# A change to a kernel

A Trainium2 kernel in raw Bass for eight cores. Each change is traced through the code before it is run; then its result is given, and at the end why.

## The inputs

From the reference program:

~~~python
kernel_name = 'mk_sandwich_d1_jaxref_1024_01be95'
def setup_inputs(seed: int = 0):
    np.random.seed(seed)
    _w = jnp.asarray
    def _L0_attn_setup():
        import jax, jax.numpy as jnp
        import numpy as np
        key = jax.random.key(seed)
        k1, k2, k3 = jax.random.split(key, 3)
        N, S, D = (8, 2048, 1024)
        x = jax.random.normal(k1, (N, S, D), dtype=jnp.float32)
        std = np.sqrt(2.0 / D).astype(np.float32)
        w_lhs = jax.random.normal(k2, (1, 1, D), dtype=jnp.float32) * std
        w_rhs = jax.random.normal(k3, (1, 1, D), dtype=jnp.float32) * std
        return {'x': x, 'w_lhs': w_lhs, 'w_rhs': w_rhs}
    _L0_attn_in = _L0_attn_setup()
    def _L0_ffn_setup():
        import jax, jax.numpy as jnp
        import numpy as np
        N_EXPERTS = 8
        TOP_K = 2
        D_MODEL = 1024
        HIDDEN = 4096
        ROUTED_H = 1024
        BATCH, SEQ = (2, 4096)
        key = jax.random.key(seed)
        ks = jax.random.split(key, 8)
        std = 0.02
        return {'x': jax.random.normal(ks[0], (BATCH, SEQ, D_MODEL), dtype=jnp.float32), 'w12': std * jax.random.normal(ks[1], (N_EXPERTS, 2 * ROUTED_H, D_MODEL), dtype=jnp.float32), 'w3': std * jax.random.normal(ks[2], (N_EXPERTS, D_MODEL, ROUTED_H), dtype=jnp.float32), 'shared_w1': std * jax.random.normal(ks[3], (HIDDEN, D_MODEL), dtype=jnp.float32), 'shared_w2': std * jax.random.normal(ks[4], (HIDDEN, D_MODEL), dtype=jnp.float32), 'shared_w3': std * jax.random.normal(ks[5], (D_MODEL, HIDDEN), dtype=jnp.float32), 'router_w': std * jax.random.normal(ks[6], (N_EXPERTS, D_MODEL), dtype=jnp.float32), 'expert_bias': jnp.zeros((N_EXPERTS,), dtype=jnp.float32)}
    _L0_ffn_in = _L0_ffn_setup()
    _d = {
        "L0_attn_x": _L0_attn_in["x"],
        "L0_attn_w_lhs": _L0_attn_in["w_lhs"],
        "L0_attn_w_rhs": _L0_attn_in["w_rhs"],
        "L0_ffn_w12": _L0_ffn_in["w12"],
        "L0_ffn_w3": _L0_ffn_in["w3"],
        "L0_ffn_shared_w1": _L0_ffn_in["shared_w1"],
        "L0_ffn_shared_w2": _L0_ffn_in["shared_w2"],
        "L0_ffn_shared_w3": _L0_ffn_in["shared_w3"],
        "L0_ffn_router_w": _L0_ffn_in["router_w"],
        "L0_ffn_expert_bias": _L0_ffn_in["expert_bias"],
    }
    _x0 = _d["L0_attn_x"]
    _d["L0_attn_x"] = jax.random.normal(jax.random.fold_in(jax.random.key(seed), 1), (8, 2048, 1024), dtype=_x0.dtype)
    del _x0
    return _d
~~~

## The kernel

This version passes the check below. Parts that the changes do not touch are left out, as marked.

~~~python
import numpy as np
import concourse.bass as bass
import concourse.mybir as mybir
from concourse.bass_utils import run_bass_kernel_spmd
F32 = mybir.dt.float32
BF16 = mybir.dt.bfloat16
I32 = mybir.dt.int32
U32 = mybir.dt.uint32
AX = mybir.AxisListType.X
ALU = mybir.AluOpType
ACT = mybir.ActivationFunctionType
P = 128
D = 1024
NCD = D // P
H_SH = 4096
NEXP = 8
RH = 1024
EPS = 1e-5
# ... lines 19 to 28 stand in the diff
        if name == set_name:
            return idx
    raise KeyError(set_name)
def build_program():
    QB = 512
    NQB = T // QB
    QT_PER_B = QB // P
    nc = bass.Bass("TRN2", target_bir_lowering=False)
    x_d = nc.dram_tensor("x", [T, D], F32, kind="ExternalInput").ap()
    wl_d = nc.dram_tensor("wl", [P, NCD], F32, kind="ExternalInput").ap()
    wr_d = nc.dram_tensor("wr", [P, NCD], F32, kind="ExternalInput").ap()
    ws_d = [nc.dram_tensor(f"ws{u}", [P, n * 3 * KB], F32, kind="ExternalInput").ap()
# ... lines 41 to 51 stand in the diff
    SB_BASE = nc.lookup_mloc(_arena).addr
    def sb_at(name, shape, dtype, off):
        fb = int(np.prod(shape[1:])) * mybir.dt.size(dtype)
        assert 0 <= off and off + fb <= ARENA_B, (name, off)
        return nc.alloc_sbuf_tensor_at(name, shape, dtype, offset=SB_BASE + off)
    a_fm = sb_at("afm", [P, NCD, T], BF16, 0)
    n1_fm = sb_at("n1fm", [P, NCD, T], BF16, 32 * KB)
    n1_tm = [sb_at(f"n1tm{i}", [P, D], BF16, (68 + 2 * i) * KB) for i in range(NT)]
    P_T = [sb_at(f"pt{b}", [P, NT, QB], BF16, (100 + 16 * b) * KB) for b in range(NQB)]
    x_off = [164, 168, 172, 192, 148, 152, 156, 160]
    x_r = [sb_at(f"xr{b}", [P, D], F32, o * KB) for b, o in enumerate(x_off)]
    sq = [sb_at(f"sq{b}", [P, NCD, P], BF16, (176 + 2 * b) * KB) for b in range(2)]
    zrow = sb_at("zrow", [P, D], BF16, 180 * KB)
    lnb = [sb_at(f"lnb{b}", [1, 512], F32, o * KB) for b, o in enumerate((182, 188))]
    negb_row = sb_at("negb", [1, T], BF16, 184 * KB)
# ... lines 67 to 73 stand in the diff
    s_w12 = [[s_all[b][n - 2][:, 0:2 * n, :].rearrange("p (n k) (c q) -> p n k c q", k=2, q=P)
              for n in (2, 3)] for b in range(2)]
    s_w3 = [[s_all[b][n - 2][:, 2 * n:3 * n, :] for n in (2, 3)] for b in range(2)]
    e_all = [sb_at(f"eall_{h}", [P, 12, KB], BF16, e_off[h]) for h in range(2)]
    e_w12 = [e_all[h][:, 0:8, :].rearrange("p (k c2) (c1 q) -> p k (c2 c1) q", k=2, q=512) for h in range(2)]
    e_w3 = [e_all[h][:, 8:12, :] for h in range(2)]
    acc = [sb_at(f"acc{i}", [P, D], F32, (116 + 4 * i) * KB) for i in range(NT)]
    xT = sb_at("xT", [P, NCD, P], BF16, 180 * KB)
    xst = sb_at("xst", [P, D], BF16, 182 * KB)
    G = sb_at("G", [P, D], BF16, 184 * KB)
    GT = sb_at("GT", [P, NCD, P], BF16, 186 * KB)
# ... lines 85 to 100 stand in the diff
    osb = [sb_at(f"osb{b}", [P, D], F32, (108 + 4 * b) * KB) for b in range(2)]
    pp = 196 * KB
    def sb_seq(name, shape, dtype):
        nonlocal pp
        t = sb_at(name, shape, dtype, pp)
        fb = int(np.prod(shape[1:])) * mybir.dt.size(dtype)
        pp += (fb + 63) // 64 * 64
        return t
    wlv = sb_seq("wlv", [P, NCD], F32)
# ... lines 110 to 115 stand in the diff
    pp = 202 * KB
    mhalf = sb_seq("mhalf", [P, 1], F32)
    onesb = sb_seq("onesb", [P, P], BF16)
# ... lines 119 to 142 stand in the diff
            self.gs = []
        def alloc(self, name, shape, dtype=F32):
            g = nc.psum_tensor(name, shape, dtype)
            h = g.__enter__()
            self.gs.append(g)
# ... lines 148 to 159 left out
    avp = [phC.alloc(f"avp{b}", [P, D], F32) for b in range(2)]
    denp = [phC.alloc(f"denp{b}", [P, 1], F32) for b in range(2)]
    logit = phC.alloc("logit", [P, 512], F32)
    tp2 = phC.alloc("tp2", [P, NCD, P], BF16)
# ... lines 164 to 166 left out
    ob = [phD.alloc(f"ob{i}", [P, 512], F32) for i in range(4)]
# ... lines 168 to 173 left out
    phE.close()
    sem_guards = []
    def mksem(name):
        g = nc.semaphore(name)
# ... lines 178 to 190 stand in the diff
    def inc(s, n=1):
        cnt[_sem_name[id(s)]] += n
        return cnt[_sem_name[id(s)]]
    def cur(s):
        return cnt[_sem_name[id(s)]]
    ops = {"sync": [], "gpsimd": [], "tensor": [], "scalar": [], "vector": []}
    def E(eng, fn, drain=False):
        ops[eng].append((fn, drain))
    def W(eng, s, v):
        E(eng, lambda e, s=s, v=v: e.wait_ge(s, v))
    def dma(eng, out_ap, in_ap, s):
        v = inc(s, 16)
        E(eng, lambda e, o=out_ap, i=in_ap, ss=s: e.dma_start(out=o, in_=i).then_inc(ss, 16))
# ... lines 204 to 210 stand in the diff
    TBL_LNEXP = _act_table_idx(nc, "natural_log_exp_and_others")
    TBL_SIG = _act_table_idx(nc, "sigmoid_and_others")
    TBL_SILU = _act_table_idx(nc, "silu_and_others")
    def load_table(idx):
        E("scalar", lambda e, idx=idx: e.add_instruction(
            mybir.InstLoadActFuncSet(name=nc.get_next_instruction_name(),
                                     act_func_set_id=idx, ins=[], outs=[])))
    load_table(TBL_LNEXP)
    waited = {}
    def wt(eng, tok):
        if tok is None:
            return
        if tok[0] == "dec":
            E(eng, lambda e: e.wait_ge(S[tok[1]], tok[2]).then_inc(S[tok[1]], -tok[2]))
        elif tok[0] == "peek":
            W(eng, S[tok[1]], tok[2])
        elif waited.get((eng, tok[0]), 0) < tok[1]:
            waited[(eng, tok[0])] = tok[1]
            W(eng, S[tok[0]], tok[1])
    def put(eng, fn, sem, drain=False):
        v = inc(S[sem])
        E(eng, lambda e: fn(e).then_inc(S[sem], 1), drain)
        return (sem, v)
    def give(eng, fn, sem):
        E(eng, lambda e: fn(e).then_inc(S[sem], 1))
    def credit(eng, sem, n=1):
        E(eng, lambda e: e.sem_inc(S[sem], n))
    def mm(out, lhsT, rhs, start, stop):
        return lambda e: e.matmul(out, lhsT, rhs, start=start, stop=stop, skip_group_check=True)
    def load(eng, out, in_, sem):
        return (sem, dma(eng, out, in_, S[sem]))
    def load_s_unit(u):
        n = S_UNITS[u]
        sl = u % 2
        dma("gpsimd", s_all[sl][n - 2][:, 0:2 * n, :],
            ws_d[u][:, 0:n * 2 * KB].rearrange("p (a b) -> p a b", b=KB), S[f"ws{sl}"])
        dma("gpsimd", s_all[sl][n - 2][:, 2 * n:3 * n, :],
            ws_d[u][:, n * 2 * KB:n * 3 * KB].rearrange("p (a b) -> p a b", b=KB), S[f"ws{sl}"])
        s_loaded[u] = (f"ws{sl}", cur(S[f"ws{sl}"]))
    def load_e_half(k, h):
        for q in range(3):
            dma("gpsimd", e_all[h][:, 4 * q:4 * q + 4, :],
                we_d[2 * k + h, :, 4 * q * KB:(4 * q + 4) * KB].rearrange("p (a b) -> p a b", b=KB),
                S[f"we{h}"])
        e_loaded[(k, h)] = (f"we{h}", cur(S[f"we{h}"]))
    s_loaded, e_loaded = {}, {}
    def V(fn, drain=True):
        E("vector", fn, drain)
    NXB = len(x_r)
    x_free, x_tok = {}, {}
    def x_load(n, buf):
        wt("sync", x_free.get(buf))
        x_tok[n] = load("sync", x_r[buf][:], x_tiled[n % NT], f"xl{buf}")
    load_table(TBL_LNEXP)
    for i in range(2):
        x_load(i, i)
    for t_, o_ in ((wlv, wl_d[:, :]), (wrv, wr_d[:, :])):
# ... lines 268 to 274 stand in the diff
        cg_tok = load("gpsimd", t_, o_, "s_cg")
    E("vector", lambda e: e.memset(mhalf[:], -0.5))
    E("vector", lambda e: e.memset(tinyv[:], 1e-30))
    E("vector", lambda e: e.memset(zrow[:], 0.0))
    z_tok = put("vector", lambda e: e.memset(zf[:], 0.0), "dve")
    wt("gpsimd", z_tok)
    wt("scalar", z_tok)
    wt("tensor", cg_tok)
    def moments(src, i, mv_):
        b = i % 2
        V(lambda e: e.bn_stats(bns[b][:, 0:6], src[:, 0:512]), False)
        V(lambda e: e.bn_stats(bns[b][:, 6:12], src[:, 512:1024]))
        V(lambda e: e.bn_aggr(mv_[:, 2 * i:2 * i + 2], bns[b][:]))
# ... lines 288 to 296 left out
    def tile(i):
        return slice(i * P, (i + 1) * P)
# ... lines 299 to 338 left out
    def ln1_bound(i):
# ... lines 340 to 352 left out
        row = lnb[blk % 2]
        brow_free[blk] = put("scalar", lambda e: e.activation(
            row[:], brow[blk % 2][:], ACT.Ln, bias=tinyv[0:1, :]), "act", drain=True)
# ... lines 356 to 379 left out
    for s in range(NT + 3):
# ... lines 381 to 394 left out
            if i % QT_PER_B == QT_PER_B - 1:
                ready += [(i // QT_PER_B, it) for it in range(i + 1)]
        for _ in range(2):
# ... lines 398 to 416 stand in the diff
        wt("tensor", exp_tok[b if g == 0 else NQB - 1])
        wt("tensor", y_free.get(g - 2))
        wt("tensor", brow_free[NQB - 1])
        for it in range(NT):
            p = P_T[b][:, it, s * P:(s + 1) * P]
            for h in range(2):
                E("tensor", mm(avp[o][:, h * 512:(h + 1) * 512], p, n1_tm[it][:, h * 512:(h + 1) * 512],
                               it == 0, it == NT - 1))
            f = mm(denp[o][:], p, onesb[:, 0:1], it == 0, it == NT - 1)
            if it == NT - 1:
                av_tok[g] = put("tensor", f, "pe")
            else:
                E("tensor", f)
    def y1(g):
        o = g % 2
        s = slice(g, g + 1)
        wt("vector", av_tok[g])
        V(lambda e: e.tensor_copy(den[:, s], denp[o][:]), False)
        moments(avp[o], g, mvy)
        V(lambda e: e.scalar_tensor_tensor(d2y[:, s], den[:, s], float(EPS), den[:, s], ALU.mult, ALU.mult))
        t = put("vector", lambda e: e.tensor_add(vey[:, s], d2y[:, s], mvy[:, 2 * g + 1:2 * g + 2]), "dve")
        ry_tok[g] = rsqrt(g, ry, vey, t)
    def y2(g):
# ... lines 440 to 442 left out
        wt("vector", x2_tok.get(g - 2))
        wt("vector", n2a_tok.get(g - 2))
        wt("vector", ry_tok[g])
        y_free[g] = x_free[g % 4] = put("vector", lambda e: e.scalar_tensor_tensor(
            x2t[o][:], avp[o][:], ry[:, s], x_r[g % 4][:], ALU.mult, ALU.add), "dve")
        V(lambda e: e.tensor_scalar(
            shift[:, s], mvy[:, 2 * g:2 * g + 1], ry[:, s], -1.0, ALU.mult, ALU.mult))
        moments(x2t[o], g, mv2)
        t = put("vector", lambda e: e.tensor_scalar(
            ve2[:, s], mv2[:, 2 * g + 1:2 * g + 2], float(EPS), None, ALU.add), "dve")
        r2_tok[g] = rsqrt(g, r2, ve2, t)
        wt("sync", y_free[g])
        x2_tok[g] = load("sync", x2s_tiled[g], x2t[o][:], f"x2{o}")
        if g + 4 < NT:
            x_load(NT + g + 4, g % 4)
    def n2a(g):
        o = g % 2
        s = slice(g, g + 1)
        wt("vector", r2_tok[g])
# ... lines 462 to 478 stand in the diff
                E("tensor", f)
        wt("vector", tp2_tok[g])
# ... lines 481 to 492 stand in the diff
    load_s_unit(0)
# ... lines 494 to 499 stand in the diff
        if g >= 1:
            n2a(g - 1)
        if g >= 3:
            logits(g - 3)
# ... lines 504 to 509 stand in the diff
            n2a(NT - 1)
            logits(NT - 3)
        n2t(g)
        if g == NT - 1:
            logits(NT - 2)
            logits(NT - 1)
    wt("gpsimd", av_tok[NT - 1])
    load_e_half(0, 0)
    BT, BX = 2, 3
    pair_free = [y_free[NT - 2], y_free[NT - 1]]
    bank_free = [None] * 4
# ... lines 521 to 525 left out
    state = {}
    s_done, e_done = {}, {}
    rel = []
    hooks = []
    post = {"u": None}
    def p1(u, tb, j, mid=None):
# ... lines 532 to 564 left out
        last_p1[0] = toks[1]
# ... lines 566 to 569 left out
    last_p1 = [None]
# ... lines 571 to 602 left out
    def load_regs(eng, lo_ap, hi_ap):
        wt(eng, state["tab"])
        lo, hi = regs[eng]
        E(eng, lambda e: e.reg_load(lo, lo_ap))
        E(eng, lambda e: e.reg_load(hi, hi_ap))
    def loop(eng, body):
# ... lines 609 to 613 left out
        lo, hi = regs[eng]
        def f(e):
            with e.If_lt(lo, hi):
                with e.Fori(lo, hi) as i:
                    i.min_val, i.max_val = 0, 38
                    reg["i"] = i
                    for fn, dr in inner:
                        fn(e)
                        if dr:
                            e.drain()
# ... lines 624 to 680 left out
    def expert(k, pending):
# ... lines 682 to 728 left out
        bank_free[0], bank_free[1] = ("dec", "cr_of", 1), None
        bank_free[BT], bank_free[BX] = None, ("peek", "cr_xT", 1)
# ... lines 731 to 734 left out
        dve_T()
    def expert_end(k):
        e_S2()
# ... lines 738 to 873 stand in the diff
        if i == 0:
            wt("gpsimd", e_done[(NEXP - 1, "act")])
            wt("gpsimd", ("peek", "cr_ys", 16))
            wt("gpsimd", e_done[NEXP - 1])
        wt("gpsimd", yg_free.get(b))
        for k in range(2):
# ... lines 880 to 886 stand in the diff
        if i % 2 == 0:
            wt("vector", yg_tok[i])
            V(lambda e: e.drain(), False)
            for k in range(2):
                yg_free[b] = put("vector", lambda e, k=k: e.scalar_tensor_tensor(
                    acc[i][:], yg[b][k][:], gt[k][:, i:i + 1], acc[i][:], ALU.mult, ALU.add), "dve", drain=True)
            return
        wt("scalar", yg_tok[i])
        for k in range(2):
            t = put("scalar", lambda e, k=k: e.activation(
                yg[b][k][:], yg[b][k][:], ACT.Copy, scale=gt[k][:, i:i + 1]), "act")
        wt("gpsimd", t)
        t = put("gpsimd", lambda e: e.tensor_tensor(yg[b][0][:], yg[b][0][:], yg[b][1][:], ALU.add), "pool")
        late.append((i, b, t))
    late = []
    def combine_late():
        if late:
            i, b, t = late.pop(0)
            wt("vector", t)
            V(lambda e: e.drain(), False)
            yg_free[b] = put("vector", lambda e: e.tensor_add(acc[i][:], acc[i][:], yg[b][0][:]), "dve", drain=True)
# ... lines 908 to 910 left out
        def f():
            combine_late()
            if i < NT:
                combine(i)
                if i % 2 == 0 and i + 3 < NT:
                    gather(i + 3)
        return f
    def final_stats(i):
        b = i % 2
        a = acc[i]
        V(lambda e: e.drain(), False)
# ... lines 922 to 927 left out
        state[("rstd", i)] = put("gpsimd", lambda e: e.tensor_tensor(
            rstd[:, i:i + 1], vpe[:, i:i + 1], mhalf[:], ALU.pow), "pool")
# ... lines 930 to 938 left out
    def final_out(i):
        b = i % 2
        wt("vector", state[("rstd", i)])
        V(lambda e: e.tensor_scalar(nmr[:, i:i + 1], mv[:, 2 * i:2 * i + 1], -1.0, None, ALU.mult))
        t = put("vector", lambda e: e.scalar_tensor_tensor(
            nmr[:, i:i + 1], nmr[:, i:i + 1], rstd[:, i:i + 1], shift[:, i:i + 1], ALU.mult, ALU.add), "dve")
        wt("scalar", t)
        wt("scalar", state.get(("out", i - 2)))
        t = put("scalar", lambda e: e.activation(osb[b][:], acc[i][:], ACT.Identity,
                                                 bias=nmr[:, i:i + 1], scale=rstd[:, i:i + 1]), "act")
        wt("gpsimd", t)
        wt("gpsimd", state[("x2", i)])
        state[("add", i)] = put("gpsimd", lambda e: e.tensor_tensor(
            osb[b][:], osb[b][:], x2r[i % NX2][:], ALU.add), "pool")
        wt("sync", state[("add", i)])
        state[("out", i)] = load("sync", out_tiled[i, :, :], osb[b][:], f"os{b}")
        if i + NX2 < NT:
            x2_load(i + NX2)
    pending = None
    for u in range(NSU):
# ... lines 959 to 966 stand in the diff
                tok = p1(u, tb, j, None if k is None else expert_mid)
                if before_e0:
                    dve_X()
                if k is not None:
                    expert_end(k)
                    if k + 1 < NEXP:
                        state["next_e"] = k + 1
                elif state.get("next_e") is not None:
                    k = state.pop("next_e")
                    wt("gpsimd", e_done[k - 1])
                    load_e_half(k, 0)
                    load_e_half(k, 1)
# ... lines 979 to 985 stand in the diff
                        x2_load(i)
                    hooks += [combine_hook(i) for i in range(NT + 1)]
            def pend(u=u, tb=tb, b=b, tok=tok):
                t = p2(u, tb, b, tok)
                if tb == 3:
                    s_done[u] = t
                    if u + 2 < NSU:
                        wt("gpsimd", t)
                        load_s_unit(u + 2)
            pending = pend
# ... lines 996 to 1003 stand in the diff
        wt("sync", state[("out", i)])
    with nc.Block() as block:
        def emit(eng, name):
            for f, dr in ops[name]:
                f(eng)
                if dr:
                    eng.drain()
        @block.sync
        def _(eng):
            emit(eng, "sync")
        @block.gpsimd
        def _(eng):
            emit(eng, "gpsimd")
        @block.tensor
        def _(eng):
            emit(eng, "tensor")
        @block.scalar
        def _(eng):
            emit(eng, "scalar")
        @block.vector
# ... lines 1024 to 1031 left out
    return np.ascontiguousarray(np.concatenate([a, b], axis=1))
def _prep_inputs(L0_attn_x, L0_attn_w_lhs, L0_attn_w_rhs, L0_ffn_w12, L0_ffn_w3,
                 L0_ffn_shared_w1, L0_ffn_shared_w2, L0_ffn_shared_w3,
                 L0_ffn_router_w, L0_ffn_expert_bias):
    f = lambda a: np.asarray(a, dtype=np.float32)
# ... lines 1037 to 1041 left out
    for u, n in enumerate(S_UNITS):
        s = slice(h, h + n * P)
        shared[f"ws{u}"] = _tiles(np.stack([w1[s], w2[s]]), w3s[:, s], n)
        h += n * P
    we = np.empty((2 * NEXP, P, 12 * KB), np.float32)
    for e in range(NEXP):
        for hf in range(2):
            s = slice(hf * 512, (hf + 1) * 512)
            a = np.stack([w12[e, :RH][s], w12[e, RH:][s]]).reshape(2, 512, NCD, P).transpose(3, 0, 2, 1)
            b = w3[e][:, s].T.reshape(4, P, D).transpose(1, 0, 2)
            we[2 * e + hf, :, :8 * KB] = a.reshape(P, 8 * KB)
            we[2 * e + hf, :, 8 * KB:] = b.reshape(P, 4 * KB)
# ... lines 1054 to 1065 stand in the diff
                        "rwt": rwt, "cst": cst, **shared})
    return in_maps
def kernel(L0_attn_x, L0_attn_w_lhs, L0_attn_w_rhs, L0_ffn_w12, L0_ffn_w3,
           L0_ffn_shared_w1, L0_ffn_shared_w2, L0_ffn_shared_w3,
           L0_ffn_router_w, L0_ffn_expert_bias):
    in_maps = _prep_inputs(L0_attn_x, L0_attn_w_lhs, L0_attn_w_rhs, L0_ffn_w12,
                           L0_ffn_w3, L0_ffn_shared_w1, L0_ffn_shared_w2,
                           L0_ffn_shared_w3, L0_ffn_router_w, L0_ffn_expert_bias)
    nc = build_program()
    res = run_bass_kernel_spmd(nc, in_maps, core_ids=list(range(len(in_maps))))
    return np.stack([np.asarray(r["out"], dtype=np.float32) for r in res.results])
~~~

## The check

Each version is built for the chip and then run in the instruction-level simulator with its race detector on. The run must end, and the outputs must be finite and agree with the reference within bounds. A version can fail by a data race, a semaphore race, a deadlock, NaN or inf, wrong values, a read of memory that it has not written, or a refusal by the build. The simulator fills memory that was never written with NaN and refuses most reads of bytes that still belong to an earlier tile. The race detector takes semaphore waits and drains, with what follows from them, as order. Queue order serves between TensorE's matmuls and transposes, except in the row-tile case below; on another engine it does not order a compute instruction's write after an earlier compute instruction's read, whatever the distance. It also counts as data races, when nothing orders them, two engines on one PSUM bank and 32-partition quadrant, reads included; two matmuls from different row tiles of one tiling mode into one bank and quadrant; and two Pool instructions in which different Q7 cores both read or both write the same 16 partitions, the cores being counted from each operand's start partition. A wait on an engine's compute instruction covers its earlier compute instructions. Most reads of SBUF or PSUM bytes last written under another tensor's name are refused, padding included.

## Change 1, to the kernel above

~~~diff
--- before.py
+++ after.py
@@ -19,10 +19,14 @@
 KB = 1024
 NT = 16
 T = NT * P
-S_UNITS = [2, 3, 3, 3, 3, 3, 3, 3, 3, 3, 3]
+S_UNITS = [3, 3, 3, 3, 3, 3, 3, 3, 3, 2, 3]
 NSU = len(S_UNITS)
 assert sum(S_UNITS) * P == H_SH
-XS_BLOCKS = 42
+NB = 16
+XS_BLOCKS = NEXP * NB + 2
+YS_BLOCKS = 40
+NR = 4
+NCST = 2 * NR * NEXP + NB + NEXP
 def _act_table_idx(nc, set_name):
     from concourse.hw_specs import get_activation_tables
     for idx, name in enumerate(get_activation_tables(nc.m.arch).keys()):
@@ -41,11 +45,10 @@
             for u, n in enumerate(S_UNITS)]
     we_d = nc.dram_tensor("we", [2 * NEXP, P, 12 * KB], F32, kind="ExternalInput").ap()
     rwt_d = nc.dram_tensor("rwt", [P, NCD * NEXP], F32, kind="ExternalInput").ap()
-    cst_d = nc.dram_tensor("cst", [P, 6 * P], F32, kind="ExternalInput").ap()
+    cst_d = nc.dram_tensor("cst", [P, 3 * P + NCST], F32, kind="ExternalInput").ap()
     x2s_d = nc.dram_tensor("x2s", [T, D], F32, kind="Internal").ap()
-    n2d_d = nc.dram_tensor("n2d", [T, D], BF16, kind="Internal").ap()
     xs_d = nc.dram_tensor("xs", [XS_BLOCKS * P, D], BF16, kind="Internal").ap()
-    ys_d = nc.dram_tensor("ys", [XS_BLOCKS * P, D], F32, kind="Internal").ap()
+    ys_d = nc.dram_tensor("ys", [YS_BLOCKS * P, D], F32, kind="Internal").ap()
     out_d = nc.dram_tensor("out", [T, D], F32, kind="ExternalOutput").ap()
     ARENA_B = 207 * KB
     _arena = nc.alloc_sbuf_tensor("arena0", [P, ARENA_B], mybir.dt.uint8)
@@ -67,7 +70,8 @@
     n2_t = sb_at("n2fm", [P, NCD, T], BF16, 0)
     n2_fm = [n2_t[:, c, :] for c in range(NCD)]
     x2t = [sb_at(f"x2t{b}", [P, D], F32, (176 + 4 * b) * KB) for b in range(2)]
-    n2tm = [sb_at(f"n2tm{b}", [P, D], BF16, (184 + 2 * b) * KB) for b in range(2)]
+    n2_off = [64, 66, 184, 186] + [100 + 2 * b for b in range(8)]
+    n2tm = [sb_at(f"n2tm{b}", [P, D], BF16, o * KB) for b, o in enumerate(n2_off)]
     s_off = [32 * KB, 50 * KB]
     e_off = [68 * KB, 92 * KB]
     s_all = [[sb_at(f"sall_{b}_{n}", [P, n * 3, KB], BF16, s_off[b]) for n in (2, 3)] for b in range(2)]
@@ -85,16 +89,7 @@
     sg = [sb_at(f"sg{b}", [P, 512], F32, (188 + 2 * b) * KB) for b in range(2)]
     ysb = sb_at("ysb", [P, D], F32, 192 * KB)
     SG = [[sb_at(f"SG{b}_{j}", [P, 512], BF16, (196 + 3 * b + j) * KB) for j in range(3)] for b in range(2)]
-    NSTG = 5
-    stg = [sb_at(f"stg{i}", [P, D], BF16, o * KB) for i, o in enumerate((180, 184, 186, 192, 194))]
-    rr = iter(range(16))
-    def rt(name, dtype=F32, n=P):
-        return sb_at(name, [P, n], dtype, 108 * KB + next(rr) * 512)
-    sc, vsc, mx8, ix8, ixf, E1, E2, tmp, prod, M = (
-        rt("sc"), rt("vsc"), rt("mx8"), rt("ix8", U32), rt("ixf"), rt("E1"), rt("E2"),
-        rt("tmp"), rt("prod"), rt("M", BF16))
-    cnt8, nb8, inc8, st8, one8, s12 = (rt("cnt8", n=8), rt("nb8", n=8), rt("inc8", n=8), rt("st8", n=8),
-                                       rt("one8", n=8), rt("s12", n=NT))
+    rprod, rhot = (sb_at(n, [P, P], F32, (192 * KB + i * 512)) for i, n in enumerate(("rprod", "rhot")))
     yg = [[sb_at(f"yg{b}_{k}", [P, D], F32, (68 + 8 * b + 4 * k) * KB) for k in range(2)] for b in range(3)]
     NX2 = 4
     x2r = [sb_at(f"x2r{b}", [P, D], F32, (92 + 4 * b) * KB) for b in range(NX2)]
@@ -110,6 +105,7 @@
     wrv = sb_seq("wrv", [P, NCD], F32)
     wprod = sb_seq("wprod", [P, NCD], F32)
     tinyv = sb_seq("tinyv", [P, 1], F32)
+    zf = sb_seq("zf", [P, P], F32)
     mv1 = sb_seq("mv1", [P, 2 * NT], F32)
     ve1, r1, nm1 = (sb_seq(n, [P, NT], F32) for n in ("ve1", "r1", "nm1"))
     assert pp <= 202 * KB
@@ -119,24 +115,30 @@
     idnb = sb_seq("idnb", [P, P], BF16)
     ltri = sb_seq("ltri", [P, P], BF16)
     rwt_sb = sb_seq("rwt", [P, NCD, NEXP], BF16)
-    biasr = sb_seq("biasr", [P, P], F32)
-    iotaE = sb_seq("iotaE", [P, P], F32)
-    thr = sb_seq("thr", [P, P], F32)
+    RC = NR * NEXP
+    csts = sb_seq("csts", [P, NCST], F32)
+    biasr, iotaE, thr, base0 = (csts[:, 0:RC], csts[:, RC:2 * RC], csts[:, 2 * RC:2 * RC + NB],
+                                csts[:, 2 * RC + NB:NCST])
+    sc, vsc, mx8, ixf, E1, E2, tmp, prod = (
+        sb_seq(n, [P, RC], F32) for n in ("sc", "vsc", "mx8", "ixf", "E1", "E2", "tmp", "prod"))
+    ix8 = sb_seq("ix8", [P, RC], U32)
+    M = sb_seq("M", [P, RC], BF16)
+    base, cnt8, nb8, inc8, st8, one8, delta = (
+        sb_seq(n, [P, NEXP], F32) for n in ("base", "cnt8", "nb8", "inc8", "st8", "one8", "delta"))
+    slot = [sb_seq(f"slot{k}", [P, NT], F32) for k in range(2)]
+    eF = [sb_seq(f"eF{k}", [P, NT], F32) for k in range(2)]
+    idy = [sb_seq(f"idy{k}", [P, NT], U32) for k in range(2)]
     idx = [sb_seq(f"idx{k}", [P, NT], U32) for k in range(2)]
     gt = [sb_seq(f"gate{k}", [P, NT], F32) for k in range(2)]
-    zf = sb_seq("zf", [P, P], F32)
     gs_i = sb_seq("gs_i", [P, NEXP], I32)
     ge_i = sb_seq("ge_i", [P, NEXP], I32)
-    bnst = [sb_seq(f"bnst{b}", [P, 12], F32) for b in range(2)]
+    gap_i = sb_seq("gap_i", [P, NEXP], I32)
     shift = sb_seq("shift", [P, NT], F32)
     mvy, mv2 = (sb_seq(n, [P, 2 * NT], F32) for n in ("mvy", "mv2"))
     vey, ry, d2y, ve2, r2, nm2, den = (
         sb_seq(n, [P, NT], F32) for n in ("vey", "ry", "d2y", "ve2", "r2", "nm2", "den"))
     bns = [sb_seq(f"bns{b}", [P, 12], F32) for b in range(2)]
-    mv = sb_seq("mv", [P, 2 * NT], F32)
-    vpe = sb_seq("vpe", [P, NT], F32)
-    rstd = sb_seq("rstd", [P, NT], F32)
-    nmr = sb_seq("nmr", [P, NT], F32)
+    mv, vpe, rstd, nmr, bnst = mv2, ve2, r2, nm2, bns
     assert pp <= 207 * KB - 64, f"persist overflow {pp}"
     class Ps:
         def __init__(self):
@@ -178,13 +180,13 @@
         h = g.__enter__()
         sem_guards.append(g)
         return h
-    names = ("s_c s_w s_cg s_z x20 x21 n20 n21 "
+    names = ("s_c s_w s_cg s_z x20 x21 "
              "pe act dve pool ws0 ws1 we0 we1 "
              "yg0 yg1 yg2 xr0 xr1 xr2 xr3 os0 os1 "
              "cr_ha cr_hb cr_h1a cr_h2a cr_h1b cr_h2b cr_sa cr_sb cr_tp cr_gt cr_o cr_of "
              "cr_xp cr_xT cr_xl cr_xf cr_y cr_ys").split()
     names += [f"xl{i}" for i in range(8)]
-    names += [f"sg{i}" for i in range(NSTG)] + [f"sct{i}" for i in range(NSTG)]
+    names += [f"sct{i}" for i in range(len(n2tm))]
     S = {n: mksem(n) for n in names}
     cnt = {n: 0 for n in names}
     _sem_name = {id(S[n]): n for n in names}
@@ -204,7 +206,6 @@
         return v
     x_tiled = x_d.rearrange("(n p) d -> n p d", p=P)
     x2s_tiled = x2s_d.rearrange("(n p) d -> n p d", p=P)
-    n2d_tiled = n2d_d.rearrange("(n p) d -> n p d", p=P)
     xs_z = xs_d.rearrange("(n p) d -> p n d", p=P)
     ys_z = ys_d.rearrange("(n p) (a d) -> p n a d", p=P, d=P)
     out_tiled = out_d.rearrange("(n p) d -> n p d", p=P)
@@ -268,7 +269,7 @@
         w_tok = load("sync", t_[:], o_, "s_w")
     for i in range(2, NXB):
         x_load(i, i)
-    for t_, o_ in ((biasr, cst_d[:, 3 * P:4 * P]), (iotaE, cst_d[:, 4 * P:5 * P]), (thr, cst_d[:, 5 * P:6 * P])):
+    for t_, o_ in ((csts, cst_d[:, 3 * P:3 * P + NCST]), (base, cst_d[:, 3 * P + NCST - NEXP:3 * P + NCST])):
         c_tok = load("sync", t_[:], o_, "s_c")
     for t_, o_ in ((idnb[:], cst_d[:, P:2 * P]), (onesb[:], cst_d[:, 0:P]), (ltri[:], cst_d[:, 2 * P:3 * P]),
                    (rwt_sb[:].rearrange("p c e -> p (c e)"), rwt_d[:, :])):
@@ -398,19 +399,19 @@
             if ready:
                 scores(*ready.pop(0))
         if s == NT - 1:
-            for z in range(3):
-                wt("sync", z_tok)
-                dma("sync", xs_z[:, z * 14:(z + 1) * 14, :],
-                    zrow[:].rearrange("p (o d) -> p o d", o=1).to_broadcast([P, 14, D]), S["s_z"])
-            for z in range(32, XS_BLOCKS):
-                dma("sync", ys_z[:, z], zf[:].rearrange("p (a d) -> p a d", a=1).to_broadcast([P, NCD, P]), S["s_z"])
+            wt("scalar", z_tok)
+            for z in range(XS_BLOCKS // 13):
+                dma("scalar", xs_z[:, z * 13:(z + 1) * 13, :],
+                    zrow[:].rearrange("p (o d) -> p o d", o=1).to_broadcast([P, 13, D]), S["s_z"])
+            for z in range(32, YS_BLOCKS):
+                dma("scalar", ys_z[:, z], zf[:].rearrange("p (a d) -> p a d", a=1).to_broadcast([P, NCD, P]), S["s_z"])
     exps()
     for g in ready:
         scores(*g)
         exps()
     z_done = ("s_z", cur(S["s_z"]))
-    av_tok, den_tok, y_free, ry_tok, r2_tok, x2_tok, n2s_tok, n2a_tok, tp2_tok, n2_tok, logit_tok = (
-        {}, {}, {}, {}, {}, {}, {}, {}, {}, {}, {})
+    av_tok, den_tok, y_free, ry_tok, r2_tok, x2_tok, n2a_tok, tp2_tok, n2_tok, logit_tok = (
+        {}, {}, {}, {}, {}, {}, {}, {}, {}, {})
     def av(g):
         b, s = g // QT_PER_B, g % QT_PER_B
         o = g % 2
@@ -462,17 +463,18 @@
         t = put("vector", lambda e: e.tensor_scalar(
             nm2[:, s], mv2[:, 2 * g:2 * g + 1], r2[:, s], -1.0, ALU.mult, ALU.mult), "dve")
         wt("scalar", t)
-        wt("scalar", n2s_tok.get(g - 2))
-        wt("scalar", tp2_tok.get(g - 2))
+        buf = g % 12
+        if g == 4:
+            wt("scalar", av_tok[3])
+        if g >= 12:
+            wt("scalar", sct[g - 12])
         n2a_tok[g] = put("scalar", lambda e: e.activation(
-            n2tm[o][:], x2t[o][:], ACT.Identity, bias=nm2[:, s], scale=r2[:, s]), "act")
-        wt("sync", n2a_tok[g])
-        n2s_tok[g] = load("sync", n2d_tiled[g], n2tm[o][:], f"n2{o}")
+            n2tm[buf][:], x2t[o][:], ACT.Identity, bias=nm2[:, s], scale=r2[:, s]), "act")
     def n2t(g):
         wt("tensor", n2a_tok[g])
         wt("tensor", n2_tok.get(g - 1))
         for c in range(NCD):
-            f = lambda e, c=c: e.transpose(tp2[:, c, :], n2tm[g % 2][:, c * P:(c + 1) * P], idnb[:])
+            f = lambda e, c=c: e.transpose(tp2[:, c, :], n2tm[g % 12][:, c * P:(c + 1) * P], idnb[:])
             if c == NCD - 1:
                 tp2_tok[g] = put("tensor", f, "pe")
             else:
@@ -481,12 +483,77 @@
         n2_tok[g] = put("vector", lambda e: e.tensor_copy(n2_t[:, :, tile(g)], tp2[:]), "dve")
     def logits(g):
         wt("tensor", n2_tok[g])
+        wt("tensor", pos_free.get(g // NR - 1))
         for c in range(NCD):
-            f = mm(logit[:, g * NEXP:(g + 1) * NEXP], n2_fm[c][:, tile(g)], rwt_sb[:, c, :], c == 0, c == NCD - 1)
+            f = mm(logit[:, (g % NR) * NEXP:(g % NR + 1) * NEXP], n2_fm[c][:, tile(g)], rwt_sb[:, c, :], c == 0, c == NCD - 1)
             if c == NCD - 1:
                 logit_tok[g] = put("tensor", f, "pe")
             else:
                 E("tensor", f)
+    pos_free, pos_tok, idx_tok, sct = {}, {}, {}, {}
+    RPOS = 128
+    def e3(t, n=NEXP):
+        return t[:].rearrange("p (i e) -> p i e", e=n)
+    def over(t, n):
+        return t[:].rearrange("p (o e) -> p o e", o=1).to_broadcast([P, n, NEXP])
+    def route_a(q):
+        wt("scalar", logit_tok[NR * q + NR - 1])
+        wt("scalar", idx_tok.get(q - 1))
+        t = put("scalar", lambda e: e.activation(sc[:], logit[:, 0:RC], ACT.Sigmoid), "act")
+        wt("vector", t)
+        wt("vector", c_tok)
+        V(lambda e: e.tensor_add(vsc[:], sc[:], biasr))
+        for i in range(NR):
+            s = slice(i * NEXP, (i + 1) * NEXP)
+            E("vector", lambda e, s=s: e.max(mx8[:, s], vsc[:, s]), i == NR - 1)
+        for i in range(NR):
+            s = slice(i * NEXP, (i + 1) * NEXP)
+            E("vector", lambda e, s=s: e.max_index(ix8[:, s], mx8[:, s], vsc[:, s]), i == NR - 1)
+        V(lambda e: e.tensor_copy(ixf[:], ix8[:]))
+        for k, Ek in enumerate((E1, E2)):
+            best = e3(ixf)[:, :, k:k + 1]
+            V(lambda e, Ek=Ek, best=best: e.tensor_tensor(
+                e3(Ek), iotaE.rearrange("p (i e) -> p i e", e=NEXP), best.to_broadcast([P, NR, NEXP]), ALU.is_equal),
+              k == 1)
+        tm = put("vector", lambda e: e.tensor_add(M[:], E1[:], E2[:]), "dve")
+        wt("tensor", tm)
+        E("tensor", mm(logit[:, RPOS:RPOS + RC], ltri[:], M[:], True, False))
+        for i in range(NR):
+            n = NR - i
+            f = mm(logit[:, RPOS + (i + 1) * NEXP:RPOS + (NR + 1) * NEXP].rearrange("p (i e) -> p i e", e=NEXP),
+                   onesb[:], M[:, i * NEXP:(i + 1) * NEXP].rearrange("p (o e) -> p o e", o=1).to_broadcast([P, n, NEXP]),
+                   False, i == NR - 1)
+            if i == NR - 1:
+                pos_tok[q] = put("tensor", f, "pe")
+            else:
+                E("tensor", f)
+        for k, Ek in enumerate((E1, E2)):
+            V(lambda e, Ek=Ek: e.tensor_mul(prod[:], Ek[:], sc[:]))
+            V(lambda e, k=k: e.reduce_sum(gt[k][:, NR * q:NR * q + NR], e3(prod), axis=AX), False)
+            E("vector", lambda e, k=k: e.tensor_copy(eF[k][:, NR * q:NR * q + NR],
+                                                     e3(ixf)[:, :, k:k + 1].rearrange("p i o -> p (i o)")), True)
+    def route_b(q):
+        cols = slice(NR * q, NR * q + NR)
+        wt("vector", pos_tok[q])
+        V(lambda e: e.tensor_tensor(
+            e3(tmp), logit[:, RPOS:RPOS + RC].rearrange("p (i e) -> p i e", e=NEXP), over(base, NR), ALU.add))
+        pos_free[q] = put("vector", lambda e: e.tensor_add(
+            base[:], base[:], logit[:, RPOS + RC:RPOS + RC + NEXP]), "dve")
+        for k, Ek in enumerate((E1, E2)):
+            V(lambda e, Ek=Ek: e.tensor_mul(prod[:], Ek[:], tmp[:]))
+            V(lambda e, k=k: e.reduce_sum(slot[k][:, cols], e3(prod), axis=AX))
+            idx_tok[q] = put("vector", lambda e, k=k: e.tensor_copy(idx[k][:, cols], slot[k][:, cols]), "dve")
+    def scatter(i):
+        b = i % 12
+        wt("gpsimd", idx_tok[i // NR])
+        wt("gpsimd", n2a_tok[i])
+        wt("gpsimd", z_done)
+        for k in range(2):
+            v = inc(S[f"sct{b}"], 16)
+            E("gpsimd", lambda e, k=k: e.indirect_dma_start(
+                out=xs_d[:, :], out_offset=bass.IndirectOffsetOnAxis(ap=idx[k][:, i:i + 1], axis=0),
+                in_=n2tm[b][:], in_offset=None).then_inc(S[f"sct{b}"], 16))
+        sct[i] = (f"sct{b}", v)
     for g in range(4):
         x_load(NT + g, g)
     wt("gpsimd", mm_s[0])
@@ -494,6 +561,7 @@
     load_s_unit(1)
     wt("vector", z_done)
     wt("scalar", z_done)
+    load_table(TBL_SIG)
     for g in range(NT):
         av(g)
         y1(g)
@@ -504,6 +572,13 @@
         if g >= 2:
             n2t(g - 2)
         y2(g)
+        q, s = divmod(g - 6, NR)
+        if q >= 0 and s == 0:
+            route_a(q)
+        if q >= 0 and s == 1:
+            route_b(q)
+        if g >= 7:
+            scatter(g - 7)
     load_table(TBL_SILU)
     def n2_turn(g):
         if g == NT - 2:
@@ -738,136 +813,86 @@
         act_out()
         rel.append(lambda t: e_done.__setitem__(k, t))
         rel_act.append(lambda t: e_done.__setitem__((k, "act"), t))
-    pos = ob[BX]
-    def r_scores():
-        wt("scalar", logit_tok[NT - 1])
+    def r_last():
         load_table(TBL_SIG)
-        state["sc"] = put("scalar", lambda e: e.activation(sc[:], logit[:, 0:P], ACT.Sigmoid), "act")
+        route_a(NT // NR - 1)
         load_table(TBL_SILU)
         credit("scalar", "cr_ys", 16)
-    stg_tok = {}
-    def stage_rows():
-        for s in ("x20", "x21", "n20", "n21"):
-            wt("sync", (s, cur(S[s])))
-        wt("sync", n2_tok[NT - 1])
-        for i in range(NSTG):
-            stg_tok[i] = load("sync", stg[i][:], n2d_tiled[i, :, :], f"sg{i}")
-    def e3(t, n=NEXP):
-        return t[:].rearrange("p (i e) -> p i e", e=n)
-    def r_best(lo, hi):
-        def f():
-            if lo == 0:
-                wt("vector", state["sc"])
-                wt("vector", c_tok)
-                V(lambda e: e.tensor_add(vsc[:], sc[:], biasr[:]))
-            for i in range(lo, hi):
-                s = slice(i * NEXP, (i + 1) * NEXP)
-                E("vector", lambda e, s=s: e.max(mx8[:, s], vsc[:, s]))
-            V(lambda e: e.drain(), False)
-            for i in range(lo, hi):
-                s = slice(i * NEXP, (i + 1) * NEXP)
-                E("vector", lambda e, s=s: e.max_index(ix8[:, s], mx8[:, s], vsc[:, s]))
-            V(lambda e: e.drain(), False)
-        return f
-    def r_hot():
-        V(lambda e: e.tensor_copy(ixf[:], ix8[:]))
-        for k, Ek in enumerate((E1, E2)):
-            V(lambda e, k=k, Ek=Ek: e.tensor_tensor(
-                e3(Ek), e3(iotaE), e3(ixf)[:, :, k:k + 1].to_broadcast([P, NT, NEXP]), ALU.is_equal))
-        tm = put("vector", lambda e: e.tensor_add(M[:], E1[:], E2[:]), "dve", drain=True)
-        wt("tensor", tm)
-        E("tensor", mm(pos[:, 0:P], ltri[:], M[:], True, False))
-        for i in range(NT):
-            n = NT - i
-            f = mm(pos[:, (i + 1) * NEXP:(NT + 1) * NEXP].rearrange("p (i e) -> p i e", e=NEXP), onesb[:],
-                   M[:, i * NEXP:(i + 1) * NEXP].rearrange("p (o e) -> p o e", o=1).to_broadcast([P, n, NEXP]),
-                   False, i == NT - 1)
-            if i == NT - 1:
-                state["pos"] = put("tensor", f, "pe")
-            else:
-                E("tensor", f)
     def r_blocks():
-        wt("vector", state["pos"])
-        V(lambda e: e.tensor_copy(cnt8[:], pos[:, P:P + NEXP]))
+        bank_free[BT] = pos_free[NT // NR - 1]
+        bank_free[BX] = n2_tok[NT - 1]
+        V(lambda e: e.drain(), False)
+        V(lambda e: e.tensor_sub(cnt8[:], base[:], base0))
         V(lambda e: e.tensor_tensor(
-            prod[:].rearrange("p (e k) -> p e k", k=NT),
-            cnt8[:].rearrange("p (e o) -> p e o", o=1).to_broadcast([P, NEXP, NT]),
-            thr[:].rearrange("p (e k) -> p e k", k=NT), ALU.is_gt))
-        V(lambda e: e.reduce_sum(nb8[:], prod[:].rearrange("p (e k) -> p e k", k=NT), axis=AX))
-        V(lambda e: e.tensor_scalar(nb8[:], nb8[:], 1.0, None, ALU.max))
+            rprod[:].rearrange("p (e k) -> p e k", k=NB),
+            cnt8[:].rearrange("p (e o) -> p e o", o=1).to_broadcast([P, NEXP, NB]),
+            thr.rearrange("p (o k) -> p o k", o=1).to_broadcast([P, NEXP, NB]), ALU.is_gt))
+        V(lambda e: e.reduce_sum(nb8[:], rprod[:].rearrange("p (e k) -> p e k", k=NB), axis=AX))
+        V(lambda e: e.tensor_scalar(nb8[:], nb8[:], 1.0, None, ALU.max), False)
         V(lambda e: e.memset(one8[:], 1.0))
-        V(lambda e: e.tensor_tensor_scan(inc8[:], one8[:], nb8[:], 0.0, ALU.mult, ALU.add))
-        V(lambda e: e.tensor_sub(st8[:], inc8[:], nb8[:]))
+        V(lambda e: e.tensor_tensor_scan(inc8[:], one8[:], nb8[:], 0.0, ALU.mult, ALU.add), False)
+        V(lambda e: e.tensor_scalar(gap_i[:], nb8[:], -1.0, float(NB), ALU.mult, ALU.add))
+        V(lambda e: e.tensor_sub(st8[:], inc8[:], nb8[:]), False)
         V(lambda e: e.tensor_copy(ge_i[:], inc8[:]))
         state["tab"] = put("vector", lambda e: e.tensor_copy(gs_i[:], st8[:]), "dve", drain=True)
-    def r_slots():
-        V(lambda e: e.tensor_scalar(st8[:], st8[:], float(P), None, ALU.mult))
-        t = put("vector", lambda e: e.tensor_tensor(
-            e3(tmp), e3(pos[:, 0:P]) if False else pos[:, 0:P].rearrange("p (i e) -> p i e", e=NEXP),
-            st8[:].rearrange("p (o e) -> p o e", o=1).to_broadcast([P, NT, NEXP]), ALU.add), "dve", drain=True)
-        bank_free[BX] = t
-        for k, Ek in enumerate((E1, E2)):
-            V(lambda e, Ek=Ek: e.tensor_mul(prod[:], Ek[:], tmp[:]))
-            V(lambda e: e.reduce_sum(s12[:], e3(prod), axis=AX))
-            state[f"idx{k}"] = put("vector", lambda e, k=k: e.tensor_copy(idx[k][:], s12[:]), "dve", drain=True)
-        wt("gpsimd", state["idx1"])
-        load_e_half(0, 1)
-    def r_gates():
-        for k, Ek in enumerate((E1, E2)):
-            V(lambda e, Ek=Ek: e.tensor_mul(prod[:], Ek[:], sc[:]))
-            V(lambda e, k=k: e.reduce_sum(gt[k][:], e3(prod), axis=AX))
-    def scatter(lo, hi):
-        def f():
-            if lo == 0:
-                for k in range(2):
-                    wt("gpsimd", state[f"idx{k}"])
-                W("gpsimd", S["s_z"], cur(S["s_z"]))
-            for i in range(lo, hi):
-                b = i % NSTG
-                wt("gpsimd", stg_tok[i])
-                for k in range(2):
-                    v = inc(S[f"sct{b}"], 16)
-                    E("gpsimd", lambda e, i=i, b=b, k=k: e.indirect_dma_start(
-                        out=xs_d[:, :], out_offset=bass.IndirectOffsetOnAxis(ap=idx[k][:, i:i + 1], axis=0),
-                        in_=stg[b][:], in_offset=None).then_inc(S[f"sct{b}"], 16))
-                sct[b] = (f"sct{b}", v)
-                if i + NSTG < NT:
-                    wt("sync", sct[b])
-                    stg_tok[i + NSTG] = load("sync", stg[b][:], n2d_tiled[i + NSTG, :, :], f"sg{b}")
-            if hi == NT:
-                blocks_begin()
-        return f
-    def paced(f, n=1):
-        def g():
-            wt("gpsimd", last_p1[0])
-            f()
-        return g
+    def r_out():
+        V(lambda e: e.scalar_tensor_tensor(delta[:], st8[:], float(P), base0, ALU.mult, ALU.subtract))
+        for k in range(2):
+            V(lambda e, k=k: e.tensor_tensor(
+                e3(rhot), iotaE[:, 0:NEXP].rearrange("p (o e) -> p o e", o=1).to_broadcast([P, NT, NEXP]),
+                eF[k][:].rearrange("p (i o) -> p i o", o=1).to_broadcast([P, NT, NEXP]), ALU.is_equal))
+            V(lambda e: e.tensor_tensor(e3(rprod), e3(rhot), over(delta, NT), ALU.mult))
+            V(lambda e: e.reduce_sum(vpe[:], e3(rprod), axis=AX))
+            state["idy"] = put("vector", lambda e, k=k: e.tensor_add(idy[k][:], vpe[:], slot[k][:]), "dve", drain=True)
     def blocks_begin():
-        for b in range(NSTG):
-            wt("sync", sct[b])
+        for i in range(4, NT):
+            wt("sync", sct[i])
+        load_regs("sync", gs_i[0:1, 0:1], ge_i[0:1, NEXP - 1:NEXP])
+        ends = [nc.alloc_register(nc.sync.engine, f"end{k}") for k in range(NEXP - 1)]
+        gaps = [nc.alloc_register(nc.sync.engine, f"gap{k}") for k in range(NEXP - 1)]
+        row, past = (nc.alloc_register(nc.sync.engine, n) for n in ("row", "past"))
+        for k in range(NEXP - 1):
+            E("sync", lambda e, k=k: e.reg_load(ends[k], ge_i[0:1, k:k + 1]))
+            E("sync", lambda e, k=k: e.reg_load(gaps[k], gap_i[0:1, k:k + 1]))
+        def rows(block):
+            def f(e):
+                g = block()
+                e.reg_mov(row, g)
+                for k in range(NEXP - 1):
+                    e.reg_alu(past, g, ends[k], op=ALU.is_ge)
+                    e.reg_alu(past, past, gaps[k], op=ALU.mult)
+                    e.reg_add(row, row, past)
+                r = e.snap(row, min_val=0, max_val=XS_BLOCKS - 1)
+                e.dma_start(out=xst[:], in_=xs_d[bass.ts(r, P), :]).then_inc(S["cr_xl"], 16)
+            E("sync", f)
+        ahead = nc.alloc_register(nc.sync.engine, "ahead")
         E("sync", lambda e: e.dma_start(out=xst[:], in_=xs_d[0:P, :]).then_inc(S["cr_xl"], 16))
         wt("sync", ("dec", "cr_xf", 1))
-        E("sync", lambda e: e.dma_start(out=xst[:], in_=xs_d[P:2 * P, :]).then_inc(S["cr_xl"], 16))
-        load_regs("sync", gs_i[0:1, 0:1], ge_i[0:1, NEXP - 1:NEXP])
+        E("sync", lambda e: e.reg_mov(ahead, 1))
+        rows(lambda: ahead)
         def sp_turn(i):
             wt("sync", ("dec", "cr_xf", 1))
-            E("sync", lambda e: e.dma_start(out=xst[:], in_=xs_d[bass.ts(i() + 2, P), :]).then_inc(S["cr_xl"], 16))
+            E("sync", lambda e: e.reg_add(ahead, ahead, 1))
+            rows(lambda: ahead)
             wt("sync", ("dec", "cr_y", 2))
             credit("sync", "cr_of")
             E("sync", lambda e: e.dma_start(out=ys_d[bass.ts(i(), P), :], in_=ysb[:]).then_inc(S["cr_ys"], 16))
         loop("sync", sp_turn)
-    sct = {}
-    def first_rows(i):
-        def g():
-            n2_turn(i)
-            if i == NT - 1:
-                r_scores()
-                stage_rows()
-        return g
-    hooks += [first_rows(NT - 2), first_rows(NT - 1)]
-    hooks += [r_best(0, 8), r_best(8, 16), r_hot, r_gates, r_blocks, r_slots]
-    for lo, hi in ((0, 2), (2, 3), (3, 5), (5, 6), (6, 8), (8, 9), (9, 11), (11, 12), (12, 14), (14, 15), (15, 16)):
-        hooks.append(paced(scatter(lo, hi)))
+    def then(*fs):
+        def f():
+            for g, a in fs:
+                g(*a)
+        return f
+    def e0_load():
+        for i in range(4, 12):
+            wt("gpsimd", sct[i])
+        load_e_half(0, 1)
+    hooks += [then((n2_turn, (NT - 2,)), (scatter, (9,))),
+              then((n2_turn, (NT - 1,)), (scatter, (10,))),
+              then((r_last, ()), (scatter, (11,))),
+              then((route_b, (NT // NR - 1,)), (r_blocks, ()), (scatter, (12,)), (e0_load, ())),
+              then((r_out, ()), (scatter, (13,))),
+              then((scatter, (14,)), (scatter, (15,)), (blocks_begin, ()))]
     yg_tok, yg_free = {}, {}
     def gather(i):
         b = i % 3
@@ -880,7 +905,7 @@
             v = inc(S[f"yg{b}"], 16)
             E("gpsimd", lambda e, k=k: e.indirect_dma_start(
                 out=yg[b][k][:], out_offset=None, in_=ys_d[:, :],
-                in_offset=bass.IndirectOffsetOnAxis(ap=idx[k][:, i:i + 1], axis=0)).then_inc(S[f"yg{b}"], 16))
+                in_offset=bass.IndirectOffsetOnAxis(ap=idy[k][:, i:i + 1], axis=0)).then_inc(S[f"yg{b}"], 16))
         yg_tok[i] = (f"yg{b}", v)
     def combine(i):
         b = i % 3
@@ -959,8 +984,8 @@
         for tb in range(4):
             b = nblk[0] % 2
             for j in range(S_UNITS[u]):
-                k = u - 2 if j == 0 and tb == 0 and 2 <= u < NEXP + 2 else None
-                before_e0 = u == 1 and tb == 3 and j == S_UNITS[1] - 1
+                k = u - 1 if j == 0 and tb == 0 and 1 <= u <= NEXP else None
+                before_e0 = u == 0 and tb == 3 and j == S_UNITS[0] - 1
                 if before_e0:
                     wt("tensor", bank_free[BX])
                     e_X()
@@ -979,7 +1004,7 @@
                 if j == 0 and pending is not None:
                     pending()
                     pending = None
-                if u == NSU - 2 and tb == 0 and j == 1:
+                if u == NEXP and tb == 0 and j == 1:
                     for i in range(3):
                         gather(i)
                     for i in range(NX2):
@@ -996,8 +1021,8 @@
             nblk[0] += 1
         if u == 0:
             banks[:] = [0, 1, 2, 3]
-        if 1 <= u <= NEXP:
-            expert(u - 1, pending)
+        if u < NEXP:
+            expert(u, pending)
             pending = None
     pending()
     for i in (NT - 2, NT - 1):
@@ -1054,12 +1079,13 @@
     rwt = np.ascontiguousarray(f(L0_ffn_router_w).reshape(NEXP, NCD, P).transpose(2, 1, 0).reshape(P, NCD * NEXP))
     wl = np.ascontiguousarray(f(L0_attn_w_lhs).reshape(NCD, P).T)
     wr = np.ascontiguousarray(f(L0_attn_w_rhs).reshape(NCD, P).T)
-    bias = np.tile(f(L0_ffn_expert_bias).reshape(1, NEXP), (P, NT))
+    bias = np.tile(f(L0_ffn_expert_bias).reshape(1, NEXP), (P, NR))
     ones = np.ones((P, P), np.float32)
-    ltri = np.triu(ones, 1)
-    iota = np.tile(np.arange(NEXP, dtype=np.float32), (P, NT))
-    thr = np.tile(np.arange(NT, dtype=np.float32) * P, (P, NEXP))
-    cst = np.ascontiguousarray(np.concatenate([ones, np.eye(P, dtype=np.float32), ltri, bias, iota, thr], axis=1))
+    iota = np.tile(np.arange(NEXP, dtype=np.float32), (P, NR))
+    thr = np.tile(np.arange(NB, dtype=np.float32) * P, (P, 1))
+    base = np.tile(np.arange(NEXP, dtype=np.float32) * (NB * P), (P, 1))
+    cst = np.ascontiguousarray(np.concatenate(
+        [ones, np.eye(P, dtype=np.float32), np.triu(ones, 1), bias, iota, thr, base], axis=1))
     in_maps = []
     for i in range(x.shape[0]):
         in_maps.append({"x": np.ascontiguousarray(x[i]), "wl": wl, "wr": wr, "we": we,
~~~

### Trace

1. Hunks in order.
   - `S_UNITS` becomes 3 first and 2 at index 9. `XS_BLOCKS` is 130, `YS_BLOCKS` 40, `NCST` 64+16+8 = 88.
   - `cst_d` is resized and `n2d_d` goes.
   - `n2tm` grows to 12 buffers at 64, 66, 184, 186 and 100..114 KB.
   - Staging and routing scratch go. `rprod` and `rhot` sit at 192 KB, with small tables in the persistent area.
   - Semaphores n20, n21 and sg* go; `sct*` grows to `sct0..11`.
   - Zero fills move to the scalar queue.
   - `n2a` picks `buf = g % 12`.
   - `logits` uses columns (g%4)*8.
   - `route_a`, `route_b` and `scatter` run inside the main loop.
   - `r_blocks`, `r_out`, `blocks_begin` and the hooks are rewritten, and gather uses `idy`.
   - Experts move one unit earlier. Host constants follow.

2. Persistent space, from 202 KB. mhalf 64, three matrices 768, rwt 128 and csts 384 give 1344. Eight RC tables 1024, ix8 128 and M 64 give 2560. Seven 64-byte tables give 3008. The five pairs slot, eF, idy, idx and gate give 3648. Three int tables 192, shift 64, mvy/mv2 256, seven statistics 448 and bns 128 give 4736. The limit is 5*1024-64 = 5056, so it fits. The 196 KB group, with 512 for `zf`, stays far below 202 KB.

3. Constants. The host concatenates 384 + 32 + 32 + 16 + 8 = 472 columns, which equals 3*P + 88. `base` is loaded from the last 8 columns under its own name. `c_tok` is 32, the full count of both loads, and `route_a` waits on it.

4. Zero fills. 130 // 13 = 10 DMAs cover all of xs, and ys blocks 32..39 are filled. The block total is at least 32 and at most 39, so every ys row has a writer. `zrow` at 180 KB is overwritten by `x2t[1]` only after `wt("vector", z_done)`.

5. Is the logit bank safe between PE and vector? At g=6, `logits(3)` and then `route_a(0)` are emitted. At g=7, `logits(4)` asks for `pos_free.get(0)`, but `route_b(0)` is emitted later in that turn, so the get returns None and no wait is made. PE therefore writes the bank with no direct wait while `route_b(0)` has still to read columns 128..167. However, `n2t(5)` follows `logits(4)` on PE, and vector executes `wt("vector", tp2_tok[g])` for it before `route_b(0)`. So `logits(4)` has finished before that read. `logits(5)` does wait on `pos_free[0]`. The start flag of `logits(4)` clears bits and not data, as the Trainium skill's PSUM page says. The turns g=11 and g=15 repeat the pattern for q=1 and q=2. No collision here.

6. Position matmuls. The first one writes columns 128..159 with start. For i=0, n=4 and the output is 136..167: columns 160..167 have clear bits and are overwritten, the rest add. For i=3, n=1 and the output is 160..167. `M` is rewritten only after vector waited on `pos_tok[q-1]`, and `sc` only after scalar waited on `idx_tok[q-1]`. The arithmetic holds.

7. Block row mapping. row = g + sum of (16 - nb_k) over the ended experts = 16e + (g - st_e). The last prefetch has g = total+1, giving 112 + nb_7 + 1, at most 129 = XS_BLOCKS-1. `gap_i`, `ge_i` and `gs_i` precede the `tab` token. It stays in bounds.

8. Buffers `n2tm[4..11]` at 100..116 KB lie on `P_T[0]` (100..116 KB). `if g == 4: wt("scalar", av_tok[3])` covers the four reads of block 0. `e_all[1]` spans 92..116 KB and is loaded only after `sct[4..11]`. That region is properly handed over.

9. Buffers `n2tm[0]` and `n2tm[1]` at 64 and 66 KB: who else owns 64..68 KB? `s_off = [32 * KB, 50 * KB]`, and `s_all` for n=3 has shape [P, 9, 1024] in BF16, which is 18432 bytes = 18 KB. Slot 1 with n=3 therefore spans 50..68 KB. `S_UNITS[1]` is 3, so unit 1 uses exactly that tensor: `[:, 0:6, :]` fills 50..62 KB and `[:, 6:9, :]` fills 62..68 KB. Rows 7 and 8 of the w3 part are the bytes of `n2tm[0]` and `n2tm[1]`.

10. Is unit 1 loaded only after those tiles are finished with? `load_s_unit(1)` directly follows `load_s_unit(0)`, before `for g in range(NT)`. At g=1, `n2a(0)` makes scalar write `n2tm[0]`. Its waits are the vector nm2 token, `r2_tok` through vector, and `z_done`; for buf 0 no branch adds one, since neither `g == 4` nor `g >= 12` holds. No wait on `ws1` stands among them.

11. Could the gpsimd work behind `rsqrt` order the DMA before scalar? Any such instruction follows the DMA only in issue. The Trainium skill's DMA page says that the full semaphore increment is what shows the data has landed. No printed line makes scalar, vector or gpsimd wait for `ws1` before `n2a(0)`. The DMA write of 62..68 KB and the ACT write of 64..66 KB are unordered.

12. The same overlap follows on: `n2a(1)` writes 66..68 KB, PE transposes and `scatter(0)`/`scatter(1)` read those tiles, and `n2a(12)`/`n2a(13)` write the same bytes again. Unit 1's second projection then reads `s_w3[1][1]` rows 7 and 8, last written under `n2tm`, as no reload of unit 1 exists. Even a lucky order of writes leaves a refused read or wrong weights later.

13. Remaining places. `rprod` and `rhot` at 192 KB follow vector's last use of `x_r[3]`, and `r_blocks` begins with a drain. `idy` is drained on vector ahead of expert 0. `bank_free[BT]` and `bank_free[BX]` are set in the fourth hook of unit 0, which has 12 `p1` calls. The bodies of `p1` and `expert` are left out, so hook pace is not certain. Nothing there precedes the overlap.

14. Weighing. The overlap of `s_all[1]` (n=3) with `n2tm[0]` and `n2tm[1]` exists on every schedule. Its first meeting is the unordered pair of the unit 1 weight DMA and the scalar write of `n2a(0)`. The stale-name read in unit 1 comes much later. The forecast is a data race.

Verdict before the run: it fails with a data race (chance of passing: 4 in 100).

### Result

The version failed with a data race.

~~~text
RaceCondition: Single-core race (core 0)
WRITE(n2tm0_82) without proper synchronization with prior op WRITE(sall_1_3_97) that updates ws1 to 32, but this WRITE only waited on ws1 >= 0. The prior op is SDMA packets on SWDGE queue 0 (qPoolDynamic) engines 0,1,2,3,4,5,6,7,8,9,10,11,12,13,14,15 (#7 on engine 0).
Prior Instruction I-539 :  PL DMACopy out=[dt.bfloat16@sall_1_3_97_set+6144:[[9216, 128], [1, 3072]]] in=[dt.float32@ws1_set+6144:[[9216, 128], [1, 3072]]] queue=qPoolDynamic mode=Copy oob_is_err=True cce_op=AluOpType.bypass single_packet=False ant_dge_precooked=False  update:S[ws1]+=16
Current Instruction I-7858 : ACT Activation out=[dt.bfloat16@n2tm0_82_set:[[1024, 128], [1, 1024]]] in=[dt.float32@x2t0_80_set:[[1024, 128], [1, 1024]], dt.float32@nm2_196_set:[[16, 128], [1, 1]], dt.float32@r2_195_set:[[16, 128], [1, 1]], 0] func=ActivationFunctionType.Identity  update:S[act]++1
~~~

## Trying a fix

Steps 9 to 12 found this fault. `sall_1_3_97` at +6144 elements, 62 to 68 KB, is unit 1's w3 DMA, I-539; `n2tm0_82`, I-7858, is `n2a(0)` at 64 KB. Only the DMA raises `ws1` to 32. Unit 1 must be the two-row unit, since its weights must outlive both tiles.

~~~diff
--- before.py
+++ after.py
@@ -20,5 +20,5 @@
 NT = 16
 T = NT * P
-S_UNITS = [3, 3, 3, 3, 3, 3, 3, 3, 3, 2, 3]
+S_UNITS = [3, 2, 3, 3, 3, 3, 3, 3, 3, 3, 3]
 NSU = len(S_UNITS)
 assert sum(S_UNITS) * P == H_SH
~~~

Unit 1 now takes 12 KB, 50 to 62 KB, clear of both tiles. The sum stays 32. Unit 3 refills 50 to 68 KB only after unit 1 finishes, behind expert 0's rows and thus the scatter waits. Unit 1 has 8 `p1` calls, but the six routing hooks fit into unit 0's 12. The risk is a hidden second fault in routing, block mapping or left-out hook code; the printed lines show none. Chance of passing: 85 in 100.

The patched version passed the check.

The pass confirms that a unit 1 ending at 62 KB cures the race; the patched version was not run on a chip. It adds no wait and gives up only the change's place for the two-block unit. "Unit 1 must be the two-row unit" is too strong, and the unit meant has two blocks, which take six rows of `s_all`: moving both tiles clear of live buffers, or loading unit 1 after their last use, would also do. The forecast's order for unit 3 and its hook pace rest on left-out bodies. No other place needs mending.

## Why change 1 failed

The deciding rule, that two writes of the same bytes need an order, comes from the message; the overlap comes from the code. In the kernel before change 1 `n2tm` sat at 184 and 186 KB, outside slot 1.

A chip is harmed too: whichever write came first, `n2a(12)` and `n2a(13)` later overwrite w3 rows that unit 1 needs and nothing reloads.

The trace in hindsight. The forecast was right, and by the real cause. Steps 9 to 11 decided it, and they hold.

The rows 7 and 8 that step 12 gives to `s_w3[1][1]` are counted in `s_all[1][1]`; within `s_w3[1][1]`, which begins at row 6, they are rows 1 and 2. Step 13 rested on left-out bodies of `p1` and `expert`. Step 5's turn at g=7 holds against the code: vector's wait on `tp2_tok[5]` precedes `route_b(0)`. The pass of the patched version bears out, in the simulator, what steps 5 and 8 say of the logit bank and the `P_T` handover, and settles the doubt on hook pace.

The later damage of step 12 has the same cause; the failing version stopped at the race and did not show it.

To carry over. When a change moves or adds buffers at fixed arena offsets, or resizes a unit beside them, compute the byte end of each form that the neighbour takes. Where a form overlaps the new buffer, look for an order between the accesses of the two: the later owner's first write must come after the earlier owner's last write and last read. Check also that the last writer is the one whose data is read later.
